# A change to a kernel

A Trainium2 kernel in Tile for eight cores. Each change is traced through the code before it is run; then its result is given, and at the end why.

## The inputs

From the reference program:

~~~python
kernel_name = 'mk_seq_postln_d1_jaxref_r4_a902ff'
_drawn_inputs = setup_float32
def setup_float32(seed: int=0):
    np.random.seed(seed)
    _w = jnp.asarray
    def _L0_attn_setup():
        import jax, jax.numpy as jnp
        import numpy as np
        DIM = 256
        N_HEADS = 16
        HEAD_DIM = DIM // N_HEADS
        SCALE = HEAD_DIM ** (-0.5)
        key = jax.random.key(0)
        k1, k2, k3 = jax.random.split(key, 3)
        x = jax.random.normal(k1, (4, 512, DIM), dtype=jnp.float32)
        w_qkv = jax.random.normal(k2, (DIM, 3 * DIM), dtype=jnp.float32) * DIM ** (-0.5)
        w_proj = jax.random.normal(k3, (DIM, DIM), dtype=jnp.float32) * DIM ** (-0.5)
        b_proj = jnp.zeros((DIM,), dtype=jnp.float32)
        return {'x': x, 'w_qkv': w_qkv, 'w_proj': w_proj, 'b_proj': b_proj}
    _L0_attn_in = _L0_attn_setup()
    def _L0_ffn_setup():
        import jax, jax.numpy as jnp
        import numpy as np
        B, C, D = (2, 512, 256)
        I = 512
        E, K = (8, 2)
        CF = 1.25
        key = jax.random.key(0)
        k1, k2, k3, k4 = jax.random.split(key, 4)
        scale = 0.02
        return {'hidden_states': jax.random.normal(k1, (B, C, D), jnp.float32), 'Wg': jax.random.normal(k2, (E, D), jnp.float32) * scale, 'W1': jax.random.normal(k3, (E, D, 2 * I), jnp.float32) * scale, 'W2': jax.random.normal(k4, (E, I, D), jnp.float32) * scale}
    _L0_ffn_in = _L0_ffn_setup()
    _d = {'L0_attn_x': _L0_attn_in['x'], 'L0_attn_w_qkv': _L0_attn_in['w_qkv'], 'L0_attn_w_proj': _L0_attn_in['w_proj'], 'L0_attn_b_proj': _L0_attn_in['b_proj'], 'L0_ffn_Wg': _L0_ffn_in['Wg'], 'L0_ffn_W1': _L0_ffn_in['W1'], 'L0_ffn_W2': _L0_ffn_in['W2']}
    _x0 = _d['L0_attn_x']
    _d['L0_attn_x'] = jax.random.normal(jax.random.fold_in(jax.random.key(0), 1), (32, 512, 256), dtype=_x0.dtype)
    del _x0
    return _d
def setup_float32(seed=0):
    import zlib
    import numpy as np
    out = dict(_drawn_inputs(seed))
    spreads = {'L0_attn_b_proj': (0.0, 0.1)}
    factors = {'L0_ffn_Wg': 3.652, 'L0_ffn_W1': 3.188, 'L0_ffn_W2': 3.181}
    for name, (base, spread) in spreads.items():
        noise = np.random.default_rng([zlib.crc32(name.encode()), seed]).standard_normal(out[name].shape)
        drawn = base * np.exp(spread * noise) if base else spread * noise
        out[name] = jnp.asarray(drawn.astype(out[name].dtype))
    for name, factor in factors.items():
        out[name] = (out[name] * factor).astype(out[name].dtype)
    return out
def setup_inputs():
    return {k: jnp.asarray(v).astype(jnp.bfloat16) for k, v in setup_float32(0).items()}
~~~

## The kernel

This version passes the check below.

~~~python
from concourse import mybir, bass
from concourse.bass import IndirectOffsetOnAxis
from concourse.ap import dram_disjoint_views
from concourse.libnrt import PhysicalAddress
from concourse.replica_groups import get_dma_mask_from_physical, logical_to_physical_core_id
BF = mybir.dt.bfloat16
F32 = mybir.dt.float32
I32 = mybir.dt.int32
U32 = mybir.dt.uint32
AF = mybir.ActivationFunctionType
ALU = mybir.AluOpType
AX = mybir.AxisListType
ET = mybir.EngineType
EPS = 1e-5
NB = 4
NT = 16
NU = 2
UB = NB // NU
UT = NT // NU
R = 512 * UB
R1 = R + 128
NJ = 2 * UT + 7
CAP = 5120
DEN_LO = 1e-24
DEN_HI = 1e33
JA = 6
HP = 400
SYNC = mybir.DependencyInfo(mybir.DependencyClass.Sync, mybir.DependencyReason.DATA)
NOSYNC = mybir.DependencyInfo(mybir.DependencyClass.NoSync, mybir.DependencyReason.DATA)
WHY = "the value is clamped or a count where it is made"
def input_shard_spec():
    return {"L0_attn_x": (("core_a", "core_b", "hbm"), None, None)}
def kernel(tc, ins, outs):
    nc = tc.nc
    x_d = ins["L0_attn_x"]
    wqkv_d = ins["L0_attn_w_qkv"]
    wp_d = ins["L0_attn_w_proj"]
    bp_d = ins["L0_attn_b_proj"]
    wg_d = ins["L0_ffn_Wg"]
    w1_d = ins["L0_ffn_W1"]
    w2_d = ins["L0_ffn_W2"]
    out = outs[0]
    from contextlib import ExitStack
    st = ExitStack()
    cp = st.enter_context(tc.sbuf_pool(name="const", bufs=1))
    ps = st.enter_context(tc.tile_pool(name="ps", bufs=1, space=bass.MemoryType.PSUM))
    dr = st.enter_context(tc.tile_pool(name="dr", bufs=1, space=bass.MemoryType.DRAM))
    def pm(shape, dt=F32):
        return ps.tile(shape, dt, tag="m", bufs=3, name="m")
    V, G, S, P = nc.vector, nc.gpsimd, nc.scalar, nc.tensor
    def rsqrt(out_, var, n, pool):
        hv = pool.tile([128, n], F32, name="hv", bufs=2)
        V.tensor_scalar(hv[:], var, EPS, None, op0=ALU.add)
        sh = pool.tile([128, n], I32, name="sh", bufs=2)
        V.tensor_scalar(sh[:], hv[:].bitcast(I32), 1, None, op0=ALU.arith_shift_right)
        V.tensor_scalar(hv[:], hv[:], -0.5, None, op0=ALU.mult)
        y = pool.tile([128, n], F32, name="yn", bufs=2)
        V.tensor_scalar(y[:].bitcast(I32), sh[:], -1.0, 1597463007.0, op0=ALU.mult, op1=ALU.add)
        for i in range(3):
            t = pool.tile([128, n], F32, name="tn", bufs=2)
            V.tensor_tensor(t[:], y[:], y[:], op=ALU.mult)
            V.tensor_tensor(t[:], t[:], hv[:], op=ALU.mult)
            V.scalar_tensor_tensor(y[:] if i < 2 else out_, t[:], 1.5, y[:], op0=ALU.add, op1=ALU.mult)
    x_sb = [cp.tile([128, 4, 256], BF, name=f"x_sb{b}") for b in range(NB)]
    def load_x(b):
        nc.sync.dma_start(out=x_sb[b][:], in_=x_d[b].rearrange("(t p) d -> p t d", p=128))
    load_x(0)
    wq_raw = cp.tile([128, 2, 768], BF, name="wq_raw")
    nc.scalar.dma_start(out=wq_raw[:], in_=wqkv_d.rearrange("(c p) f -> p c f", p=128))
    for b in range(1, NB):
        load_x(b)
    wp_pad = cp.tile([128, 4, 264], BF, name="wp_pad")
    G.memset(wp_pad[:], 0.0)
    wp_v = wp_d.rearrange("(m q a p r) d -> p q r m a d", m=2, q=2, a=2, p=2)
    wg_raw = cp.tile([8, 256], BF, name="wg_raw")
    brow = cp.tile([1, 8], BF, name="brow")
    bias = cp.tile([128, 256], BF, name="bias")
    bT = cp.tile([128, 2], BF, name="bT")
    for j in range(4):
        for m in range(2):
            nc.scalar.dma_start(out=wp_pad[32 * j:32 * j + 16, 2 * m:2 * m + 2, 0:256], in_=wp_v[j // 2][j % 2][:, m])
    nc.scalar.dma_start(out=wg_raw[:], in_=wg_d[:, :])
    nc.scalar.dma_start(out=bias[:], in_=bp_d[:].unsqueeze(0).to_broadcast([128, 256]))
    nc.scalar.dma_start(out=bT[:], in_=bp_d.rearrange("(c p) -> p c", p=128))
    ident = cp.tile([128, 128], BF, name="ident")
    G.memset(ident[:], 0.0)
    G.affine_select(out=ident[:], in_=ident[:], compare_op=ALU.not_equal, fill=1.0, base=0,
                    pattern=[[-1, 128]], channel_multiplier=1)
    hrow = cp.tile([128, 4], F32, name="hrow")
    for a in range(4):
        V.tensor_reduce(hrow[:, a:a + 1], ident[:].rearrange("p (j a r) -> p j a r", a=4, r=16)[:, :, a, :],
                        axis=AX.XY, op=ALU.add)
    v_aug = [cp.tile([128, 4, 16, 32], BF, name=f"v_aug{b}") for b in range(2)]
    for b in range(2):
        G.memset(v_aug[b][:], 1.0)
    upper = cp.tile([128, 128], BF, name="upper")
    G.memset(upper[:], 0.0)
    G.affine_select(out=upper[:], in_=upper[:], compare_op=ALU.is_ge, fill=1.0, base=0,
                    pattern=[[-1, 128]], channel_multiplier=1)
    ones = cp.tile([128, 128], BF, name="ones")
    V.memset(ones[:], 1.0)
    it = cp.tile([128, 8], I32, name="it")
    G.iota(it[:], pattern=[[-1, 8]], base=8, channel_multiplier=0)
    w8 = cp.tile([128, 8], F32, name="w8")
    V.tensor_copy(w8[:], it[:])
    er = cp.tile([128, 8], F32, name="er")
    V.tensor_scalar(er[:], w8[:], -float(R1), 8.0 * R1, op0=ALU.mult, op1=ALU.add)
    itj = cp.tile([1, NJ], I32, name="itj")
    G.iota(itj[:], pattern=[[1, NJ]], base=0, channel_multiplier=0)
    jt = cp.tile([1, NJ], F32, name="jt")
    V.tensor_copy(jt[:], itj[:])
    itr = cp.tile([128, 8, 8], I32, name="itr")
    G.iota(itr[:], pattern=[[1, 8], [-1, 8]], base=0, channel_multiplier=0)
    tri = cp.tile([128, 8, 8], F32, name="tri")
    V.tensor_scalar(tri[:], itr[:], 0.0, None, op0=ALU.is_gt)
    reset = cp.tile([128, 8, 4], F32, name="reset")
    V.memset(reset[:], 1.0)
    V.memset(reset[:, :, 0:1], 0.0)
    zero8 = cp.tile([128, 8], F32, name="zero8")
    V.memset(zero8[:], 0.0)
    zero = cp.tile([128, 256], BF, name="zero")
    V.memset(zero[:], 0.0)
    x1 = cp.tile([128, NT, 256], BF, name="x1")
    mv = cp.tile([128, NT, 2], F32, name="mv")
    rstd = cp.tile([128, NT], F32, name="rstd")
    lraw = cp.tile([128, NT, 8], F32, name="lraw")
    den = cp.tile([128, 8, 32], F32, name="den")
    oh = [cp.tile([128, NT, 8], F32, name=f"oh{k}") for k in range(2)]
    pos = cp.tile([128, NT, 8], F32, name="pos")
    gt = [cp.tile([128, NT], F32, name=f"gt{k}") for k in range(2)]
    cnt = [cp.tile([128, 8], F32, name=f"cnt{b}") for b in range(NB)]
    tb = [cp.tile([128, 8], F32, name=f"tb{u}") for u in range(NU)]
    wreg = [cp.tile([1, NJ], I32, name=f"wreg{u}") for u in range(NU)]
    rreg = [cp.tile([1, NJ], I32, name=f"rreg{u}") for u in range(NU)]
    hs = cp.tile([128, JA, 2, 512], BF, name="hs")
    wall = cp.tile([128, 8, 3072], BF, name="wall")
    wallf = wall[:].rearrange("p e f -> p (e f)")
    xs_d = [dr.tile([8 * R1 + 128, 256], BF, name=f"xs_d{u}") for u in range(NU)]
    ys_d = [dr.tile([NJ * 128, 256], BF, name=f"ys_d{u}") for u in range(NU)]
    for u in range(NU):
        nc.sync.dma_start(out=xs_d[u][8 * R1:, :], in_=zero[:])
    yviews = [dram_disjoint_views(ys_d[u], NJ) for u in range(NU)]
    wgT = cp.tile([128, 2, 8], BF, name="wgT")
    swg = cp.tile([128, 8], F32, name="swg")
    def setup_proj():
        for c in range(2):
            t = pm([128, 8], BF)
            P.transpose(t[:], wg_raw[:, 128 * c:128 * c + 128], ident[0:8, 0:8])
            V.tensor_copy(wgT[:, c, :], t[:])
        yield 500
        for g in range(4):
            t = pm([128, 2, 128], BF)
            for c in range(2):
                P.transpose(t[:, c, :], wp_pad[:, g, 128 * c:128 * c + 128], ident[:])
            wpT = ap.tile([128, 2, 128], BF, name="wpT", bufs=2)
            V.tensor_copy(wpT[:], t[:])
            yield 500
            t2 = pm([128, 8])
            for c in range(2):
                P.matmul(t2[:], lhsT=wpT[:, c, :], rhs=wgT[:, c, :], start=c == 0, stop=c == 1)
            V.tensor_copy(wp_pad[:, g, 256:264], t2[:])
        yield 500
        t = pm([1, 8])
        for c in range(2):
            P.matmul(t[:], lhsT=bT[:, c:c + 1], rhs=wgT[:, c, :], start=c == 0, stop=c == 1)
        V.tensor_copy(brow[:], t[:])
        t = pm([128, 8])
        for c in range(2):
            P.matmul(t[:], lhsT=ones[:], rhs=wgT[:, c, :], start=c == 0, stop=c == 1)
        V.tensor_copy(swg[:], t[:])
        yield 200
    chain = []
    def chained(i):
        if len(chain) >= 2:
            tc.add_manual_dep(i.ins, chain[-2].ins.name, SYNC, reason="small transfers stay quick")
        chain.append(i)
    def clear_xs(u, tag):
        er_ = rp.tile([1, 8], I32, name="crow", bufs=1)
        V.tensor_tensor(er_[:], er[0:1, :], cnt[u * UB + UB - 1][0:1, :], op=ALU.add)
        for r in nc.values_load_multi_w_load_instructions(er_[:], engines=[ET.SP], min_val=0, max_val=8 * R1 - 128,
                                                          skip_runtime_bounds_check_because=WHY)[1]:
            i = nc.sync.dma_start(out=xs_d[u][bass.ds(r, 128), :], in_=zero[:])
            key = f"scatter{u}{tag}"
            tc.declare_no_dep(i.ins, group=key, reason="no assignment has a slot there")
            tc.add_to_no_dep_group(key, i.ins)
    def load_expert(e):
        for dst, src in ((wall[:, e, 0:2048].rearrange("p (c f) -> p c f", c=2), w1_d[e].rearrange("(c p) f -> p c f", p=128)),
                         (wall[:, e, 2048:3072].rearrange("p (c d) -> p c d", c=4), w2_d[e].rearrange("(c p) d -> p c d", p=128))):
            chained(G.dma_start(out=dst, in_=src))
    T = {}
    def prep_items(b):
        def xt():
            xT = ap.tile([128, 2, 512], BF, name="xT", bufs=3)
            T["xT", b] = xT
            for c in range(2):
                t = pm([128, 512], BF)
                for k in range(4):
                    P.transpose(t[:, 128 * k:128 * k + 128], x_sb[b][:, k, 128 * c:128 * c + 128], ident[:])
                V.tensor_copy(xT[:, c, :], t[:])
                yield 512
        def v(k):
            xT = T["xT", b]
            t = pm([128, 2, 256])
            for s in range(2):
                for c in range(2):
                    P.matmul(t[:, s, :], lhsT=xT[:, c, 128 * (k + s):128 * (k + s) + 128], rhs=wq_raw[:, c, 512:768],
                             start=c == 0, stop=c == 1)
                    yield 256
            V.tensor_copy(v_aug[b % 2][:, k:k + 2, :, 0:16], t[:].rearrange("p s (h r) -> p s h r", r=16))
        def q(m):
            if m == 0:
                T["q", b] = ap.tile([128, 2, 512], BF, name="q", bufs=2)
            t = pm([128, 512])
            for c in range(2):
                P.matmul(t[:], lhsT=wq_raw[:, c, 128 * m:128 * m + 128], rhs=T["xT", b][:, c, :], start=c == 0, stop=c == 1)
                yield 512
            V.tensor_copy(T["q", b][:, m, :], t[:])
        def k(m):
            if m == 0:
                T["k", b] = ap.tile([128, 8, 512], BF, name="k", bufs=2)
            t = pm([128, 512])
            for c in range(2):
                P.matmul(t[:], lhsT=wq_raw[:, c, 256 + 128 * m:384 + 128 * m], rhs=T["xT", b][:, c, :], start=c == 0, stop=c == 1)
                yield 512
            kf = ap.tile([128, 512], BF, name="kf", bufs=2)
            V.tensor_copy(kf[:], t[:])
            for a in range(4):
                V.tensor_scalar(T["k", b][:, 4 * m + a, :], kf[:], hrow[:, a:a + 1], None, op0=ALU.mult)
        return dict(x=xt(), q0=q(0), k0=k(0), v0=v(0), v2=v(2), q1=q(1), k1=k(1))
    def prep_order(d):
        return [d[k] for k in ("x", "q0", "k0", "v0", "v2", "q1", "k1")]
    queue = []
    late = []
    def pump(cols):
        while queue and cols > 0:
            try:
                cols -= next(queue[0])
            except StopIteration:
                queue.pop(0)
    def drain():
        pump(1 << 30)
    def run(*gens):
        for g in gens:
            for _ in g:
                pass
    def prep_guard(b):
        xT = T["xT", b]
        indcol = ap.tile([128, 1], F32, name="indcol")
        V.tensor_reduce(indcol[:], ident[:].rearrange("p (j r) -> p j r", r=32)[:, :, 16], axis=AX.X, op=ALU.add)
        pads = []
        for i in range(2):
            dst = ap.tile([128, 8, 512], BF, name="k", bufs=2)
            for g in range(4):
                m, a = g // 2, g % 2
                w = ap.tile([128, 2, 4, 32], BF, name="wpad", bufs=1)
                V.memset(w[:], 0.0)
                for c in range(2):
                    for j in range(4):
                        h = 256 * i + 128 * m + 64 * (j % 2) + 32 * a + 16 * (j // 2)
                        V.tensor_copy(w[:, c, j, 0:16], wq_raw[:, c, h:h + 16])
                t = pm([128, 512])
                for c in range(2):
                    P.matmul(t[:], lhsT=w[:, c].rearrange("p j r -> p (j r)"), rhs=xT[:, c, :], start=c == 0, stop=c == 1)
                if i == 0:
                    V.tensor_copy(dst[:, g, :], t[:])
                else:
                    V.tensor_scalar(dst[:, g, :], t[:], indcol[:], None, op0=ALU.add)
            pads.append(dst)
        qT, kT = pads
        for qt in range(4):
            mx = ap.tile([128, 16], F32, name="mx", bufs=1)
            for h in range(16):
                g, j = h // 4, h % 4
                t = pm([128, 512])
                P.matmul(t[:], lhsT=qT[32 * j:32 * j + 32, g, 128 * qt:128 * qt + 128],
                         rhs=kT[32 * j:32 * j + 32, g, :], start=True, stop=True)
                V.tensor_reduce(mx[:, h:h + 1], t[:], axis=AX.X, op=ALU.max)
            mm = ap.tile([128, 16, 32], BF, name="mm", bufs=1)
            V.memset(mm[:], 0.0)
            V.tensor_scalar(mm[:, :, 16], mx[:], -1.0, None, op0=ALU.mult)
            t = pm([128, 4, 128], BF)
            for g in range(4):
                P.transpose(t[:, g, :], mm[:, 4 * g:4 * g + 4, :].rearrange("p j r -> p (j r)"), ident[:])
            V.tensor_tensor(qT[:, 0:4, 128 * qt:128 * qt + 128], qT[:, 0:4, 128 * qt:128 * qt + 128], t[:], op=ALU.add)
        T["q", b], T["k", b] = qT, kT
    def attention(b, plan, guard=False):
        pend = None
        def av_step(g, kc, es):
            if kc == 0:
                T["av"] = ps.tile([128, 512], F32, tag="av", bufs=1, name="av")
            av = T["av"]
            for j in range(4):
                P.matmul(av[32 * j:32 * j + 32, :], lhsT=v_aug[b % 2][:, kc, 8 * (g // 2) + 4 * (j % 2) + 2 * (g % 2) + j // 2, :],
                         rhs=es[j // 2][:, j % 2, :], start=kc == 0, stop=kc == 3)
            if kc == 3:
                a = ap.tile([128, 512], F32, name="avs", bufs=5)
                V.tensor_copy(a[:], av[:])
                if b == NB - 1 and g == 3:
                    normalise_here(b, g, a)
                elif b == NB - 1 and g == 2:
                    normalise(b, g, [a])
                elif g % 2 == 0:
                    T["a"] = a
                else:
                    normalise(b, g - 1, [T["a"], a])
        def normalise(b, g, aa):
            dd = dr.tile([8, 512], F32, name="dd", bufs=3)
            for i, a in enumerate(aa):
                nc.sync.dma_start(out=dd[4 * i:4 * i + 4, :], in_=a[16:128:32, :])
            T["dd"] = dd
            n = 64 * len(aa)
            dn = den[0:n, 2 * b + g // 2, :]
            nc.sync.dma_start(out=dn, in_=dd[0:4 * len(aa), :].rearrange("h (a f) -> (h a) f", f=32))
            def rest(after):
                rec = ap.tile([128, 32], F32, name="rec", bufs=3)
                i = V.reciprocal(rec[0:n, :], dn)
                if after is not None:
                    tc.add_manual_dep(i.ins, after.ins.name, NOSYNC, reason="the transfer takes a while")
                rd = dr.tile([8, 512], F32, name="rd", bufs=3)
                nc.sync.dma_start(out=rd[0:4 * len(aa), :].rearrange("h (a f) -> (h a) f", f=32), in_=rec[0:n, :])
                rb = ap.tile([128, 2, 512], F32, name="rb", bufs=1)
                for j in range(4):
                    nc.sync.dma_start(out=rb[32 * j:32 * j + 32, 0:len(aa), :],
                                      in_=rd[0:4 * len(aa), :].rearrange("(i j) q -> j i q", j=4)[j].unsqueeze(0).to_broadcast([32, len(aa), 512]))
                def scale(after):
                    for i, a in enumerate(aa):
                        oT = ap.tile([128, 512], BF, name="oT", bufs=6)
                        m = V.tensor_tensor(oT[:], a[:], rb[:, i, :], op=ALU.mult)
                        if after is not None:
                            tc.add_manual_dep(m.ins, after.ins.name, NOSYNC, reason="the transfer takes a while")
                        T["oT", b, g + i] = oT
                if guard:
                    scale(None)
                else:
                    late.append([4, scale])
            if guard:
                rest(None)
            else:
                late.append([4 if g == 2 and b < NB - 1 else 3, rest])
        def normalise_here(b, g, a):
            dd = T["dd"]
            nc.sync.dma_start(out=dd[4:8, :], in_=a[16:128:32, :])
            nc.sync.dma_start(out=den[64:128, 2 * b + 1, :], in_=dd[4:8, :].rearrange("h (a f) -> (h a) f", f=32))
            rf = pm([128, 512])
            V.stream_shuffle(rf[:], a[:], [16 + i % 16 for i in range(32)])
            for c in range(4):
                V.reciprocal(rf[:, 128 * c:128 * c + 128], rf[:, 128 * c:128 * c + 128])
            oT = ap.tile([128, 512], BF, name="oT", bufs=6)
            V.tensor_tensor(oT[:], a[:], rf[:], op=ALU.mult)
            T["oT", b, g] = oT
        steps = [(g, kc) for g in range(4) for kc in range(4)]
        def scores(g, kc, pr):
            with tc.high_priority(offset=HP):
                sc = ps.tile([128, 2, 512], F32, tag="sc", bufs=2, name="sc")
                for jj in range(2):
                    if guard:
                        rows, gq, gk = slice(32 * (2 * pr + jj), 32 * (2 * pr + jj) + 32), g, g
                    else:
                        rows, gq, gk = slice(64 * jj, 64 * jj + 64), g // 2, 2 * g + pr
                    qk = P.matmul(sc[:, jj, :], lhsT=T["k", b][rows, gk, 128 * kc:128 * kc + 128],
                             rhs=T["q", b][rows, gq, :], start=True, stop=True)
                e = ap.tile([128, 2, 512], BF, name="e", bufs=6)
                S.activation(e[:], sc[:], AF.Exp, scale=0.25)
            return e, qk
        for s, (g, kc) in enumerate(steps):
            queue.extend(plan.get(s, []))
            e0, _ = scores(g, kc, 0)
            pump(700)
            e1, qk = scores(g, kc, 1)
            for item in late:
                item[0] -= 1
            while late and late[0][0] == 0:
                late.pop(0)[1](qk)
            if pend:
                with tc.high_priority(offset=HP):
                    av_step(*pend)
            pend = (g, kc, [e0, e1])
            pump(400)
            if plan.get("drain") == s:
                drain()
        with tc.high_priority(offset=HP):
            av_step(*pend)
    def tail_items(b):
        def residual():
            xb = ap.tile([128, 4, 256], F32, name="xb", bufs=1)
            G.tensor_tensor(xb[:], x_sb[b][:], bias[:].unsqueeze(1).to_broadcast([128, 4, 256]), op=ALU.add)
            T["xb", b] = xb
            yield 0
        def proj(k):
            n = 4 * b + k
            xT = T["xT", b]
            y = pm([128, 264])
            for g in range(4):
                P.matmul(y[:], lhsT=T["oT", b, g][:, 128 * k:128 * k + 128], rhs=wp_pad[:, g, :], start=g == 0, stop=False)
                yield 264
            P.matmul(y[:, 256:264], lhsT=ones[0:1, :], rhs=brow[:], start=False, stop=False)
            for c in range(2):
                P.matmul(y[:, 256:264], lhsT=xT[:, c, 128 * k:128 * k + 128], rhs=wgT[:, c, :], start=False, stop=c == 1)
            yield 100
            z = ap.tile([128, 256], F32, name="z1", bufs=4)
            T["z1", n] = z
            V.tensor_tensor(z[:], y[:, 0:256], T["xb", b][:, k, :], op=ALU.add)
            V.tensor_copy(lraw[:, n, :], y[:, 256:264])
            bn = ap.tile([128, 6], F32, name="bn", bufs=4)
            V.bn_stats(bn[:], z[:])
            V.bn_aggr(mv[:, n, :], bn[:])
            if k == 3:
                sl = slice(4 * b, 4 * b + 4)
                rsqrt(rstd[:, sl], mv[:, sl, 1], 4, ap)
                for n in range(4 * b, 4 * b + 4):
                    V.tensor_scalar(x1[:, n, :], T["z1", n][:], mv[:, n, 0:1], rstd[:, n:n + 1], op0=ALU.subtract, op1=ALU.mult)
        return [residual()] + [proj(k) for k in range(4)]
    def bc(a, n=4):
        return a.unsqueeze(2).to_broadcast([128, n, 8])
    def bce(a, n=4):
        return a.unsqueeze(1).to_broadcast([128, n, 8])
    def t8(name, n=4):
        return rp.tile([128, n, 8], F32, name=name, bufs=1)
    def tn(name, n=4):
        return rp.tile([128, n], F32, name=name, bufs=1)
    def route(b, tag):
        it = route_(b, tag)
        while True:
            with tc.high_priority(offset=HP):
                try:
                    next(it)
                except StopIteration:
                    return
            yield 1 << 20
    def route_(b, tag):
        u, sl = b // UB, slice(4 * b, 4 * b + 4)
        lg = t8("lg")
        V.tensor_tensor(lg[:], bc(mv[:, sl, 0]), bce(swg[:]), op=ALU.mult)
        V.tensor_tensor(lg[:], lraw[:, sl, :], lg[:], op=ALU.subtract)
        V.tensor_tensor(lg[:], lg[:], bc(rstd[:, sl]), op=ALU.mult)
        top = []
        src = lg
        for k in range(2):
            m = tn(f"m{k}")
            V.tensor_reduce(m[:], src[:], axis=AX.X, op=ALU.max)
            eq = t8(f"eq{k}")
            V.tensor_tensor(eq[:], src[:], bc(m[:]), op=ALU.is_equal)
            V.tensor_tensor(eq[:], eq[:], bce(w8[:]), op=ALU.mult)
            c = tn(f"c{k}")
            V.tensor_reduce(c[:], eq[:], axis=AX.X, op=ALU.max)
            V.tensor_tensor(oh[k][:, sl, :], bce(w8[:]), bc(c[:]), op=ALU.is_equal)
            top.append(m)
            if k == 0:
                l2 = t8("l2")
                V.scalar_tensor_tensor(l2[:], oh[0][:, sl, :], -1e30, lg[:], op0=ALU.mult, op1=ALU.add)
                src = l2
        sel = rp.tile([128, 4, 8], BF, name="sel", bufs=1)
        V.tensor_tensor(sel[:], oh[0][:, sl, :], oh[1][:, sl, :], op=ALU.add)
        yield
        pre = pm([128, 2, 4, 8])
        P.matmul(pre[:, 0].rearrange("p t e -> p (t e)"), lhsT=upper[:], rhs=sel[:].rearrange("p t e -> p (t e)"), start=True, stop=True)
        P.matmul(pre[:, 1].rearrange("p t e -> p (t e)"), lhsT=ones[:], rhs=sel[:].rearrange("p t e -> p (t e)"), start=True, stop=True)
        totc = rp.tile([128, 8, 4], F32, name="totc", bufs=1)
        V.tensor_copy(totc[:], pre[:, 1].rearrange("p t e -> p e t"))
        cum = rp.tile([128, 8, 4], F32, name="cum", bufs=1)
        V.tensor_tensor_scan(cum[:].rearrange("p e t -> p (e t)"), reset[:].rearrange("p e t -> p (e t)"),
                             totc[:].rearrange("p e t -> p (e t)"), 0.0, op0=ALU.mult, op1=ALU.add)
        carry = zero8 if b % UB == 0 else cnt[b - 1]
        ps_ = pos[:, sl, :]
        V.tensor_tensor(ps_, cum[:].rearrange("p e t -> p t e"), totc[:].rearrange("p e t -> p t e"), op=ALU.subtract)
        V.tensor_tensor(ps_, ps_, pre[:, 0], op=ALU.add)
        V.tensor_tensor(ps_, ps_, bce(carry[:]), op=ALU.add)
        V.tensor_tensor(cnt[b][:], carry[:], cum[:, :, 3], op=ALU.add)
        slotf = t8("slotf")
        V.tensor_tensor(slotf[:], ps_, bce(er[:]), op=ALU.add)
        slots = []
        for k in range(2):
            w = t8(f"w{k}")
            V.tensor_tensor(w[:], slotf[:], oh[k][:, sl, :], op=ALU.mult)
            sf = tn(f"sf{k}")
            V.tensor_reduce(sf[:], w[:], axis=AX.X, op=ALU.add)
            si = rp.tile([128, 4], U32, name=f"si{k}", bufs=2)
            V.tensor_copy(si[:], sf[:])
            slots.append(si)
        for n in range(4):
            for k in range(2):
                i = G.indirect_dma_start(out=xs_d[u][:, :], out_offset=IndirectOffsetOnAxis(ap=slots[k][:, n:n + 1], axis=0),
                                         in_=x1[:, 4 * b + n, :], in_offset=None)
                key = f"scatter{u}{tag}"
                tc.declare_no_dep(i.ins, group=key, reason="every assignment has a slot of its own")
                tc.add_to_no_dep_group(key, i.ins)
        d = tn("d")
        V.tensor_tensor(d[:], top[1][:], top[0][:], op=ALU.subtract)
        th = tn("th")
        S.activation(th[:], d[:], AF.Tanh, scale=-0.5)
        V.tensor_scalar(gt[0][:, sl], th[:], 0.5, 0.5, op0=ALU.mult, op1=ALU.add)
        V.tensor_scalar(gt[1][:, sl], th[:], -0.5, 0.5, op0=ALU.mult, op1=ALU.add)
    def table(u, tag=""):
        clear_xs(u, tag)
        c = cnt[u * UB + UB - 1]
        ti = rp.tile([128, 8], I32, name="ti", bufs=1)
        V.tensor_scalar(ti[:], c[:], 127.0, None, op0=ALU.add)
        V.tensor_scalar(ti[:], ti[:], 7, None, op0=ALU.arith_shift_right)
        tf = rp.tile([128, 8], F32, name="tf", bufs=1)
        V.tensor_copy(tf[:], ti[:])
        tcum = rp.tile([128, 8], F32, name="tcum", bufs=1)
        V.tensor_tensor_scan(tcum[:], ones[:, 0:8], tf[:], 0.0, op0=ALU.mult, op1=ALU.add)
        ge = rp.tile([1, NJ, 8], F32, name="ge", bufs=1)
        V.tensor_tensor(ge[:], tcum[0:1, :].unsqueeze(1).to_broadcast([1, NJ, 8]),
                        jt[:].unsqueeze(2).to_broadcast([1, NJ, 8]), op=ALU.is_le)
        ef = rp.tile([1, NJ], F32, name="ef", bufs=1)
        V.tensor_reduce(ef[:], ge[:], axis=AX.X, op=ALU.add)
        V.tensor_scalar(ef[:], ef[:], 7.0, None, op0=ALU.min)
        V.tensor_scalar(wreg[u][:], ef[:], 3072.0, None, op0=ALU.mult)
        V.scalar_tensor_tensor(ef[:], ge[:, :, 7], 1000.0, ef[:], op0=ALU.mult, op1=ALU.add)
        V.tensor_tensor(ge[:], ge[:], tf[0:1, :].unsqueeze(1).to_broadcast([1, NJ, 8]), op=ALU.mult)
        bf = rp.tile([1, NJ], F32, name="bf", bufs=1)
        V.tensor_reduce(bf[:], ge[:], axis=AX.X, op=ALU.add)
        V.tensor_tensor(bf[:], jt[:], bf[:], op=ALU.subtract)
        V.tensor_scalar(bf[:], bf[:], 128.0, None, op0=ALU.mult)
        V.scalar_tensor_tensor(bf[:], ef[:], float(R1), bf[:], op0=ALU.mult, op1=ALU.add)
        V.tensor_scalar(rreg[u][:], bf[:], 8.0 * R1, None, op0=ALU.min)
        V.tensor_tensor(tb[u][:], tcum[:], tf[:], op=ALU.subtract)
        V.tensor_scalar(tb[u][:], tb[u][:], 128.0, None, op0=ALU.mult)
    def regs(t, j0, eng, hi):
        n = min(8, NJ - j0)
        return nc.values_load_multi_w_load_instructions(t[0:1, j0:j0 + n], engines=[eng], min_val=0, max_val=hi,
                                                        skip_runtime_bounds_check_because=WHY)[1]
    def moe_regs(u, what):
        pe, sp = [], []
        for j0 in range(0, NJ, 8):
            pe.extend(regs(wreg[u], j0, ET.PE, 7 * 3072))
            if what == "all":
                sp.extend(regs(rreg[u], j0, ET.SP, 8 * R1))
        return pe, sp
    def moe1a(u, j, rg):
        with tc.high_priority(offset=60):
            xg = rp.tile([128, 256], BF, name="xg", bufs=6)
            nc.sync.dma_start(out=xg[:], in_=xs_d[u][bass.ds(rg[1][j], 128), :])
            t = pm([128, 2, 128], BF)
            for c in range(2):
                P.transpose(t[:, c, :], xg[:, 128 * c:128 * c + 128], ident[:])
            xgT = rp.tile([128, 2, 128], BF, name="xgT", bufs=4)
            V.tensor_copy(xgT[:], t[:])
        T["xgT", u, j] = xgT
    def moe1b(u, j, rg, direct):
        pe, xgT = rg[0], T["xgT", u, j]
        if direct:
            h = ps.tile([128, 2, 512], F32, tag="sc", bufs=2, name="h")
            hh = [h[:, 0, :], h[:, 1, :]]
        else:
            hh = [pm([128, 512])[:] for i in range(2)]
        for i in range(2):
            for c in range(2):
                P.matmul(hh[i], lhsT=xgT[:, c, :], rhs=wallf[:, bass.ds(pe[j] + (c * 1024 + i * 512), 512)],
                         start=c == 0, stop=c == 1)
                yield 512
        if direct:
            gl = rp.tile([128, 512], BF, name="gl", bufs=2)
            S.activation(gl[:], hh[0], AF.Gelu)
            hm = rp.tile([128, 512], BF, name="hm", bufs=3)
            V.tensor_tensor(hm[:], gl[:], hh[1], op=ALU.mult)
            T["hm", u, j] = hm[:]
        else:
            for i in range(2):
                V.tensor_copy(hs[:, j, i, :], hh[i])
            T["hm", u, j] = hs[:, j, 0, :]
    def gelus():
        S.activation(hs[:, :, 0, :], hs[:, :, 0, :], AF.Gelu)
        for j in range(JA):
            V.tensor_tensor(hs[:, j, 0, :], hs[:, j, 0, :], hs[:, j, 1, :], op=ALU.mult)
    def moe2a(u, j):
        t = pm([128, 4, 128], BF)
        for c in range(4):
            P.transpose(t[:, c, :], T["hm", u, j][:, 128 * c:128 * c + 128], ident[:])
        hT = rp.tile([128, 4, 128], BF, name="hT", bufs=3)
        S.copy(hT[:], t[:])
        T["hT", u, j] = hT
    def moe2b(u, j, rg):
        pe, hT = rg[0], T["hT", u, j]
        y = pm([128, 256])
        for c in range(4):
            P.matmul(y[:], lhsT=hT[:, c, :], rhs=wallf[:, bass.ds(pe[j] + (2048 + c * 256), 256)], start=c == 0, stop=c == 3)
        ysb = rp.tile([128, 256], BF, name="ysb", bufs=4)
        S.copy(ysb[:], y[:])
        nc.sync.dma_start(out=yviews[u][j][128 * j:128 * j + 128, :], in_=ysb[:])
    def early(u, rg, n):
        for j in range(n):
            for i in range(3 if j == 0 else 1):
                jj = i if j == 0 else j + 2
                if jj < n:
                    moe1a(u, jj, rg())
                    yield 256
            yield from moe1b(u, j, rg(), False)
    def pipeline(work, rg, at={}):
        full = [w for w in work if not w[2]]
        for u, j, _ in full[:2]:
            moe1a(u, j, rg[u])
        nxt = 2
        for i in range(len(work) + 2):
            for f in at.get(i, []):
                f()
            if i < len(work) and not work[i][2]:
                if nxt < len(full):
                    moe1a(full[nxt][0], full[nxt][1], rg[full[nxt][0]])
                    nxt += 1
                run(moe1b(work[i][0], work[i][1], rg[work[i][0]], True))
            if 1 <= i <= len(work):
                moe2a(*work[i - 1][:2])
            if i >= 2:
                u, j, _ = work[i - 2]
                moe2b(u, j, rg[u])
    for e in range(8):
        load_expert(e)
    rp = st.enter_context(tc.sbuf_pool(name="rp", bufs=1))
    man = st.enter_context(tc.manual_schedule(engines={ET.PE}))
    with tc.sbuf_pool(name="ap", bufs=1) as ap:
        pr = [prep_items(b) for b in range(NB)]
        rt = [route(b, "") for b in range(NB)]
        rgs = {}
        def do(f):
            f()
            yield 0
        def names(b, *keys):
            return [pr[b][k] for k in keys]
        def part(g):
            try:
                yield next(g) and 1
            except StopIteration:
                pass
        def plan(**kw):
            p = {}
            for d in kw.pop("more", []):
                for k, v in d.items():
                    p.setdefault(k, []).extend(v)
            for k, v in kw.items():
                k = int(k[1:]) if k[0] == "w" else k
                if k == "drain":
                    p[k] = v
                else:
                    p[k] = p.get(k, []) + v
            return p
        def rg0():
            rgs[0] = moe_regs(0, "all")
        run(*names(0, "x", "q0", "k0"))
        moe = early(0, lambda: rgs[0], JA)
        def some(g, n):
            for _ in range(n):
                c = next(g, None)
                if c is None:
                    return
                yield c
        def settle(b):
            run(*prep_order(pr[b]))
        attention(0, plan(w0=names(0, "v0", "v2"), drain=0, w1=names(0, "q1", "k1"), w3=[setup_proj()],
                          w6=list(prep_order(pr[1]))))
        settle(1)
        attention(1, plan(w0=list(prep_order(pr[2])), w9=tail_items(0), w14=[part(rt[0])]))
        settle(2)
        attention(2, plan(w0=names(3, "x", "q0"), w2=[part(rt[0])] + names(3, "k0", "v0", "v2", "q1", "k1"), w9=tail_items(1),
                          w13=[part(rt[1])]))
        settle(3)
        attention(3, plan(w0=[part(rt[1]), do(lambda: table(0))], w9=tail_items(2), w11=[do(rg0), moe], w13=[part(rt[2])]))
        run(part(rt[2]))
        while late:
            late.pop(0)[1](None)
        b1 = rp.tile([128, 2], F32, name="b1")
        dall = den[:].rearrange("p a f -> p (a f)")
        V.tensor_reduce(b1[:, 0:1], dall, axis=AX.X, op=ALU.max)
        V.tensor_reduce(b1[:, 1:2], dall, axis=AX.X, op=ALU.min)
        b2 = rp.tile([128, 2], F32, name="b2")
        V.tensor_scalar(b2[:, 0:1], b1[:, 0:1], DEN_HI, None, op0=ALU.is_gt)
        V.tensor_scalar(b2[:, 1:2], b1[:, 1:2], DEN_LO, None, op0=ALU.is_lt)
        bad = rp.tile([128, 1], BF, name="bad")
        V.tensor_tensor(bad[:], b2[:, 0:1], b2[:, 1:2], op=ALU.add)
        drain()
        run(*tail_items(3))
        fp = pm([1, 1])
        P.matmul(fp[:], lhsT=bad[:], rhs=ones[:, 0:1], start=True, stop=True)
        fi = rp.tile([1, 1], I32, name="fi")
        V.tensor_copy(fi[:], fp[:])
        _, (flag,) = nc.values_load_multi_w_load_instructions(fi[:], min_val=0, max_val=1024, skip_runtime_bounds_check_because=WHY)
        with tc.If(flag > 0):
            for b in range(NB):
                d = prep_items(b)
                run(d["x"], d["v0"], d["v2"])
                prep_guard(b)
                attention(b, {}, True)
                run(*tail_items(b))
                if b < NB - 1:
                    run(route(b, "x"))
            table(0, "x")
            rgx = moe_regs(0, "all")
            run(early(0, lambda: rgx, JA))
    mp = st.enter_context(tc.sbuf_pool(name="mp", bufs=1))
    call = mp.tile([128, 8, 8], F32, name="call")
    prev = mp.tile([128, NU, 8], F32, name="prev")
    def exchange():
        ctot = mp.tile([128, 8], F32, name="ctot")
        V.tensor_tensor(ctot[:], cnt[UB - 1][:], cnt[NB - 1][:], op=ALU.add)
        with tc.collective(replica_groups=[list(range(8))], shared_outs=[call[:]], sems=1) as cc:
            (recv,) = cc.sems
            inc = cc.remote_dma_broadcast_einops(call[:], ctot[:], remote_sem=recv, repeat="R p f -> S p R f")
            cc.wait_inc(recv, inc, acquire=[call[:]])
        pid = V.partition_id()
        lower = mp.tile([128, 8, 8], F32, name="lower")
        V.tensor_tensor(lower[:], call[:].rearrange("p r e -> p e r"),
                        tri[:, bass.ds(pid, 1), :].to_broadcast([128, 8, 8]), op=ALU.mult)
        V.tensor_reduce(prev[:, 0, :], lower[:], axis=AX.X, op=ALU.add)
        V.tensor_tensor(prev[:, 1, :], prev[:, 0, :], cnt[UB - 1][:], op=ALU.add)
    gsl = {}
    def gather_slots(u):
        sl = slice(UT * u, UT * u + UT)
        yrow = mp.tile([128, UT, 8], F32, name="yrow", bufs=1)
        V.tensor_tensor(yrow[:], pos[:, sl, :], bce(tb[u][:], UT), op=ALU.add)
        for k in range(2):
            w = mp.tile([128, UT, 8], F32, name="gw", bufs=2)
            V.tensor_tensor(w[:], yrow[:], oh[k][:, sl, :], op=ALU.mult)
            sf = mp.tile([128, UT], F32, name="gsf", bufs=2)
            V.tensor_reduce(sf[:], w[:], axis=AX.X, op=ALU.add)
            si = mp.tile([128, UT], U32, name=f"gs{k}", bufs=2)
            V.tensor_copy(si[:], sf[:])
            gsl[u, k] = si
    def gates(u):
        sl = slice(UT * u, UT * u + UT)
        kp = mp.tile([128, UT, 8], F32, name="kp", bufs=1)
        V.tensor_tensor(kp[:], pos[:, sl, :], bce(prev[:, u, :], UT), op=ALU.add)
        V.tensor_scalar(kp[:], kp[:], float(CAP), None, op0=ALU.is_lt)
        for k in range(2):
            w = mp.tile([128, UT, 8], F32, name="gw", bufs=2)
            V.tensor_tensor(w[:], kp[:], oh[k][:, sl, :], op=ALU.mult)
            sf = mp.tile([128, UT], F32, name="gsf", bufs=2)
            V.tensor_reduce(sf[:], w[:], axis=AX.X, op=ALU.add)
            V.tensor_tensor(gt[k][:, sl], gt[k][:, sl], sf[:], op=ALU.mult)
    fin = mp.tile([128, NT, 256], BF, name="fin")
    def combine(u, n0, w=4):
        zs, mv2 = [], mp.tile([128, w, 2], F32, name="mv2", bufs=2)
        for i in range(w):
            n = UT * u + n0 + i
            r = []
            for k in range(2):
                rk = mp.tile([128, 256], BF, name=f"r{k}", bufs=8)
                G.indirect_dma_start(out=rk[:], out_offset=None, in_=ys_d[u][:, :],
                                     in_offset=IndirectOffsetOnAxis(ap=gsl[u, k][:, n0 + i:n0 + i + 1], axis=0))
                r.append(rk)
            z = mp.tile([128, 256], F32, name="z", bufs=6)
            V.scalar_tensor_tensor(z[:], r[0][:], gt[0][:, n:n + 1], x1[:, n, :], op0=ALU.mult, op1=ALU.add)
            V.scalar_tensor_tensor(z[:], r[1][:], gt[1][:, n:n + 1], z[:], op0=ALU.mult, op1=ALU.add)
            bn = mp.tile([128, 6], F32, name="bn2", bufs=4)
            V.bn_stats(bn[:], z[:])
            V.bn_aggr(mv2[:, i, :], bn[:])
            zs.append(z)
        rr2 = mp.tile([128, w], F32, name="rr2", bufs=2)
        rsqrt(rr2[:], mv2[:, :, 1], w, mp)
        for i in range(w):
            V.tensor_scalar(fin[:, UT * u + n0 + i, :], zs[i][:], mv2[:, i, 0:1], rr2[:, i:i + 1], op0=ALU.subtract, op1=ALU.mult)
    ev = mp.tile([128, 8, NT, 256], BF, name="ev")
    def ship(cc, pieces):
        outv = [out[4 * r:4 * r + 4].rearrange("b (t p) d -> p (b t) d", p=128) for r in range(8)]
        for arm in tc.SwitchCoreId([ET.Pool, ET.SP], n=256):
            r, base = arm.logical % 8, arm.logical - arm.logical % 8
            phys = [logical_to_physical_core_id(base + i, arm.node_id_4) for i in range(8)]
            to = PhysicalAddress.from_phys(phys[0], node_id=arm.node_id_4)
            masks = [0] + [get_dma_mask_from_physical(phys[i], phys[0]) for i in range(1, 8)]
            assert phys[r] == arm.pa.phys
            if r == 0:
                cc.wait_entry_barrier(synchronizes=[ev[:]])
            for t, w, sem in pieces:
                if r:
                    cc.remote_dma(ev[:, r, t:t + w, :].rearrange("p t d -> p (t d)"),
                                  fin[:, t:t + w, :].rearrange("p t d -> p (t d)"), remote_sem=sem,
                                  pid=to.pnc, routing_id=to.rid, dma_engine_mask=masks[r])
                else:
                    nc.sync.dma_start(out=outv[0][:, t:t + w, :], in_=fin[:, t:t + w, :])
                    cc.wait_inc(sem, sum(bin(m).count("1") for m in masks), acquire=[ev[:, :, t:t + w, :]])
                    for i in range(1, 8):
                        nc.sync.dma_start(out=outv[i][:, t:t + w, :], in_=ev[:, i, t:t + w, :])
    rg = {0: moe_regs(0, "all")}
    gelus()
    def rg1():
        rg[1] = moe_regs(1, "all")
    work = [(0, j, False) for j in range(JA, NJ)] + [(0, j, True) for j in range(JA)] + [(1, j, False) for j in range(NJ)]
    at = {0: [lambda: run(part(rt[3]))], 4: [lambda: run(part(rt[3])), lambda: table(1)],
          9: [exchange, lambda: gather_slots(0), lambda: gates(0), lambda: gather_slots(1), lambda: gates(1)], NJ - JA - 4: [rg1]}
    for i in range(2):
        at[NJ + 4 + 6 * i] = [lambda i=i: combine(0, 4 * i)]
    pipeline(work, rg, at)
    with tc.collective(replica_groups=[list(range(8))], shared_outs=[ev[:]], sems=6) as cc:
        ship(cc, [(0, 4, cc.sems[0]), (4, 4, cc.sems[1])])
        combine(1, 0)
        combine(1, 4)
        ship(cc, [(8 + 2 * i, 2, cc.sems[2 + i]) for i in range(4)])
    st.close()
~~~

## The check

Each version is built for the chip and then run in the instruction-level simulator with its race detector on. The run must end, and the outputs must be finite and agree with the reference within bounds. A version can fail by a data race, a semaphore race, a deadlock, NaN or inf, wrong values, a read of memory that it has not written, or a refusal by the build. The simulator fills memory that was never written with NaN and refuses most reads of bytes that still belong to an earlier tile. Tile gives a tile its slot at its first write; tiles of one tag take their slots in the order in which the code first writes them, while other ready work may be reordered; a deadlock over slots is found when the kernel is built.

## Change 1, to the kernel above

~~~diff
--- before.py
+++ after.py
@@ -187,10 +187,12 @@
         for dst, src in ((wall[:, e, 0:2048].rearrange("p (c f) -> p c f", c=2), w1_d[e].rearrange("(c p) f -> p c f", p=128)),
                          (wall[:, e, 2048:3072].rearrange("p (c d) -> p c d", c=4), w2_d[e].rearrange("(c p) d -> p c d", p=128))):
             chained(G.dma_start(out=dst, in_=src))
-    T = {}
+    T = {"guard": False}
+    def few(n, g):
+        return g if T["guard"] else n
     def prep_items(b):
         def xt():
-            xT = ap.tile([128, 2, 512], BF, name="xT", bufs=3)
+            xT = ap.tile([128, 2, 512], BF, name="xT", bufs=few(3, 1))
             T["xT", b] = xT
             for c in range(2):
                 t = pm([128, 512], BF)
@@ -222,7 +224,7 @@
             for c in range(2):
                 P.matmul(t[:], lhsT=wq_raw[:, c, 256 + 128 * m:384 + 128 * m], rhs=T["xT", b][:, c, :], start=c == 0, stop=c == 1)
                 yield 512
-            kf = ap.tile([128, 512], BF, name="kf", bufs=2)
+            kf = ap.tile([128, 512], BF, name="kf", bufs=few(2, 1))
             V.tensor_copy(kf[:], t[:])
             for a in range(4):
                 V.tensor_scalar(T["k", b][:, 4 * m + a, :], kf[:], hrow[:, a:a + 1], None, op0=ALU.mult)
@@ -293,7 +295,7 @@
                 P.matmul(av[32 * j:32 * j + 32, :], lhsT=v_aug[b % 2][:, kc, 8 * (g // 2) + 4 * (j % 2) + 2 * (g % 2) + j // 2, :],
                          rhs=es[j // 2][:, j % 2, :], start=kc == 0, stop=kc == 3)
             if kc == 3:
-                a = ap.tile([128, 512], F32, name="avs", bufs=5)
+                a = ap.tile([128, 512], F32, name="avs", bufs=few(5, 3))
                 V.tensor_copy(a[:], av[:])
                 if b == NB - 1 and g == 3:
                     normalise_here(b, g, a)
@@ -312,7 +314,7 @@
             dn = den[0:n, 2 * b + g // 2, :]
             nc.sync.dma_start(out=dn, in_=dd[0:4 * len(aa), :].rearrange("h (a f) -> (h a) f", f=32))
             def rest(after):
-                rec = ap.tile([128, 32], F32, name="rec", bufs=3)
+                rec = ap.tile([128, 32], F32, name="rec", bufs=few(3, 1))
                 i = V.reciprocal(rec[0:n, :], dn)
                 if after is not None:
                     tc.add_manual_dep(i.ins, after.ins.name, NOSYNC, reason="the transfer takes a while")
@@ -324,7 +326,7 @@
                                       in_=rd[0:4 * len(aa), :].rearrange("(i j) q -> j i q", j=4)[j].unsqueeze(0).to_broadcast([32, len(aa), 512]))
                 def scale(after):
                     for i, a in enumerate(aa):
-                        oT = ap.tile([128, 512], BF, name="oT", bufs=6)
+                        oT = ap.tile([128, 512], BF, name="oT", bufs=few(6, 4))
                         m = V.tensor_tensor(oT[:], a[:], rb[:, i, :], op=ALU.mult)
                         if after is not None:
                             tc.add_manual_dep(m.ins, after.ins.name, NOSYNC, reason="the transfer takes a while")
@@ -345,7 +347,7 @@
             V.stream_shuffle(rf[:], a[:], [16 + i % 16 for i in range(32)])
             for c in range(4):
                 V.reciprocal(rf[:, 128 * c:128 * c + 128], rf[:, 128 * c:128 * c + 128])
-            oT = ap.tile([128, 512], BF, name="oT", bufs=6)
+            oT = ap.tile([128, 512], BF, name="oT", bufs=few(6, 4))
             V.tensor_tensor(oT[:], a[:], rf[:], op=ALU.mult)
             T["oT", b, g] = oT
         steps = [(g, kc) for g in range(4) for kc in range(4)]
@@ -359,7 +361,7 @@
                         rows, gq, gk = slice(64 * jj, 64 * jj + 64), g // 2, 2 * g + pr
                     qk = P.matmul(sc[:, jj, :], lhsT=T["k", b][rows, gk, 128 * kc:128 * kc + 128],
                              rhs=T["q", b][rows, gq, :], start=True, stop=True)
-                e = ap.tile([128, 2, 512], BF, name="e", bufs=6)
+                e = ap.tile([128, 2, 512], BF, name="e", bufs=few(6, 4))
                 S.activation(e[:], sc[:], AF.Exp, scale=0.25)
             return e, qk
         for s, (g, kc) in enumerate(steps):
@@ -666,40 +668,27 @@
         b2 = rp.tile([128, 2], F32, name="b2")
         V.tensor_scalar(b2[:, 0:1], b1[:, 0:1], DEN_HI, None, op0=ALU.is_gt)
         V.tensor_scalar(b2[:, 1:2], b1[:, 1:2], DEN_LO, None, op0=ALU.is_lt)
-        bad = rp.tile([128, 1], BF, name="bad")
+        bad = cp.tile([128, 1], BF, name="bad")
         V.tensor_tensor(bad[:], b2[:, 0:1], b2[:, 1:2], op=ALU.add)
         drain()
         run(*tail_items(3))
-        fp = pm([1, 1])
-        P.matmul(fp[:], lhsT=bad[:], rhs=ones[:, 0:1], start=True, stop=True)
-        fi = rp.tile([1, 1], I32, name="fi")
-        V.tensor_copy(fi[:], fp[:])
-        _, (flag,) = nc.values_load_multi_w_load_instructions(fi[:], min_val=0, max_val=1024, skip_runtime_bounds_check_because=WHY)
-        with tc.If(flag > 0):
-            for b in range(NB):
-                d = prep_items(b)
-                run(d["x"], d["v0"], d["v2"])
-                prep_guard(b)
-                attention(b, {}, True)
-                run(*tail_items(b))
-                if b < NB - 1:
-                    run(route(b, "x"))
-            table(0, "x")
-            rgx = moe_regs(0, "all")
-            run(early(0, lambda: rgx, JA))
     mp = st.enter_context(tc.sbuf_pool(name="mp", bufs=1))
-    call = mp.tile([128, 8, 8], F32, name="call")
+    call = mp.tile([128, 8, 9], F32, name="call")
+    ctot = mp.tile([128, 9], F32, name="ctot")
     prev = mp.tile([128, NU, 8], F32, name="prev")
+    def any_bad():
+        fp = pm([128, 1])
+        P.matmul(fp[:], lhsT=ones[:], rhs=bad[:], start=True, stop=True)
+        V.tensor_copy(ctot[:, 8:9], fp[:])
     def exchange():
-        ctot = mp.tile([128, 8], F32, name="ctot")
-        V.tensor_tensor(ctot[:], cnt[UB - 1][:], cnt[NB - 1][:], op=ALU.add)
+        V.tensor_tensor(ctot[:, 0:8], cnt[UB - 1][:], cnt[NB - 1][:], op=ALU.add)
         with tc.collective(replica_groups=[list(range(8))], shared_outs=[call[:]], sems=1) as cc:
             (recv,) = cc.sems
             inc = cc.remote_dma_broadcast_einops(call[:], ctot[:], remote_sem=recv, repeat="R p f -> S p R f")
             cc.wait_inc(recv, inc, acquire=[call[:]])
         pid = V.partition_id()
         lower = mp.tile([128, 8, 8], F32, name="lower")
-        V.tensor_tensor(lower[:], call[:].rearrange("p r e -> p e r"),
+        V.tensor_tensor(lower[:], call[:, :, 0:8].rearrange("p r e -> p e r"),
                         tri[:, bass.ds(pid, 1), :].to_broadcast([128, 8, 8]), op=ALU.mult)
         V.tensor_reduce(prev[:, 0, :], lower[:], axis=AX.X, op=ALU.add)
         V.tensor_tensor(prev[:, 1, :], prev[:, 0, :], cnt[UB - 1][:], op=ALU.add)
@@ -749,7 +738,6 @@
         rsqrt(rr2[:], mv2[:, :, 1], w, mp)
         for i in range(w):
             V.tensor_scalar(fin[:, UT * u + n0 + i, :], zs[i][:], mv2[:, i, 0:1], rr2[:, i:i + 1], op0=ALU.subtract, op1=ALU.mult)
-    ev = mp.tile([128, 8, NT, 256], BF, name="ev")
     def ship(cc, pieces):
         outv = [out[4 * r:4 * r + 4].rearrange("b (t p) d -> p (b t) d", p=128) for r in range(8)]
         for arm in tc.SwitchCoreId([ET.Pool, ET.SP], n=256):
@@ -775,11 +763,38 @@
     def rg1():
         rg[1] = moe_regs(1, "all")
     work = [(0, j, False) for j in range(JA, NJ)] + [(0, j, True) for j in range(JA)] + [(1, j, False) for j in range(NJ)]
-    at = {0: [lambda: run(part(rt[3]))], 4: [lambda: run(part(rt[3])), lambda: table(1)],
+    at = {0: [lambda: run(part(rt[3]))], 4: [lambda: run(part(rt[3])), lambda: table(1), any_bad],
           9: [exchange, lambda: gather_slots(0), lambda: gates(0), lambda: gather_slots(1), lambda: gates(1)], NJ - JA - 4: [rg1]}
     for i in range(2):
         at[NJ + 4 + 6 * i] = [lambda i=i: combine(0, 4 * i)]
     pipeline(work, rg, at)
+    gf = mp.tile([1, 1], F32, name="gf")
+    V.tensor_reduce(gf[:], call[0:1, :, 8], axis=AX.X, op=ALU.add)
+    fi = mp.tile([1, 1], I32, name="fi")
+    V.tensor_copy(fi[:], gf[:])
+    _, (flag,) = nc.values_load_multi_w_load_instructions(fi[:], min_val=0, max_val=1024, skip_runtime_bounds_check_because=WHY)
+    with tc.If(flag > 0):
+        T["guard"] = True
+        with tc.sbuf_pool(name="apx", bufs=1) as ap:
+            for b in range(NB):
+                d = prep_items(b)
+                run(d["x"], d["v0"], d["v2"])
+                prep_guard(b)
+                attention(b, {}, True)
+                run(*tail_items(b))
+                run(route(b, "x"))
+        table(0, "x")
+        table(1, "x")
+        rgx = {u: moe_regs(u, "all") for u in range(NU)}
+        pipeline([(u, j, False) for u in range(NU) for j in range(NJ)], rgx)
+        exchange()
+        for u in range(NU):
+            gather_slots(u)
+            gates(u)
+        for n in range(0, UT, 4):
+            combine(0, n)
+    ep = st.enter_context(tc.sbuf_pool(name="ep", bufs=1))
+    ev = ep.tile([128, 8, NT, 256], BF, name="ev")
     with tc.collective(replica_groups=[list(range(8))], shared_outs=[ev[:]], sems=6) as cc:
         ship(cc, [(0, 4, cc.sems[0]), (4, 4, cc.sems[1])])
         combine(1, 0)
~~~

### Trace

1. Diff in order.
- `T = {"guard": False}`, `few(n, g)`: guard-time buffer counts for tags xT, kf, avs, rec, oT, e.
- `bad` moves from `rp` to `cp`; the flag matmul, `fi` and the `tc.If` leave the `ap` block.
- `call` becomes [128,8,9]; `ctot` becomes one [128,9] tile; `any_bad` fills column 8 through a PSUM "m" tile.
- `exchange` writes `ctot[:, 0:8]`; `lower` reads `call[:, :, 0:8]`.
- `ev` moves from `mp` to a new pool `ep`.
- `any_bad` is placed at trip 4.
- After `pipeline`: `gf`, `fi`, `flag`, then an `If` with pool `apx`, four guarded batches, both tables, a full pipeline, `exchange`, `gather_slots`, `gates`, `combine(0, ...)`.

2. Do the guard counts hold up in program order? `xT` with 1: batch b's last reader is `proj(3)`, traced before batch b+1's `xt`. `e` with 4: step s makes e0 and e1 while `pend` holds two more, four live, and `av_step(*pend)` frees two before step s+1. `avs` with 3: at most two wait for `normalise`, which under the guard runs `rest(None)` and `scale(None)` on the spot. `oT` with 4: g=0..3, all read by that batch's `proj`. `rec` with 1 is read by the `rd` transfer before the next pair. The counts suffice. `kf` is not reached, since the guard skips `q` and `k`.

3. Does `ap` resolve inside the helpers? `with tc.sbuf_pool(name="apx", bufs=1) as ap` rebinds the kernel's local `ap`, which the closures read at call time. They see `apx`.

4. Space. `apx`: k 16 KiB, e 8, avs 6, xT 2, rb 4, oT 4, xb 4, z1 4, mm 1, wpad 0.5, and small ones: about 50 KiB. `ev` is 8·16·256·2 = 64 KiB and opens after `apx` closes, so the peak above `mp` stays at 64 KiB. The tiles of `mp` grow only by `call`'s 32 bytes, `ctot`'s 4 and two scalars, before padding.

5. Is `any_bad` legal? lhsT is `ones` [128,128] bf16, rhs is `bad` [128,1] bf16, output [128,1] F32 in one bank. VectorE copies from PSUM to SBUF `ctot[:, 8:9]`. `bad` is written by `V.tensor_tensor(bad[:], ...)` earlier. The "m" tile is read at once, so its slot returns. Trip 4 comes before trip 9, so column 8 is filled before the broadcast, and `ctot[:, 0:8]` is filled in `exchange` itself. All nine columns have a writer.

6. Broadcast shape: `"R p f -> S p R f"` puts [128,9] at `call[:, R, :]`; rank R covers bytes 36R to 36R+35, with no overlap between ranks. `cc.wait_inc(..., acquire=[call[:]])` precedes the readers. `gf` reduces `call[0:1, :, 8]`, eight F32 values, to [1,1]. With healthy denominators `bad` is 0 everywhere, so `flag` is 0 on every core. The drawn inputs give scaled scores of moderate size; sums of 512 exponentials lie far inside 1e-24 to 1e33. The `If` body is built but not executed. The flag is the same on all cores, so the collective in the body would be entered by all or none.

7. Registers: `rgx` loads 23 values per unit on PE and on SP, 46 live on each at the start of the guarded pipeline. In the main pipeline `rg1` is loaded at trip 13, when fewer of unit 0's are still needed. The register limit is not printed, and the Trainium skill does not say; this remains a residual risk of refusal. How the builder treats a collective inside an `If` is likewise not shown.

8. What does the code after the `If` read, and was it written when the body is skipped? `combine(1, 0)` and `combine(1, 4)` read `x1`, `gt`, `ys_d[1]` and `gsl[1, k]`. The first two are single `cp` tiles, with the same handle before and inside the body. `ys_d[1]` is a single DRAM tile. `fin` is one `mp` tile.

9. `gsl` is different. It is a Python dict, and `gather_slots` contains `si = mp.tile([128, UT], U32, name=f"gs{k}", bufs=2)` followed by `gsl[u, k] = si`. Call by call, for k=0:
- trip 9, `gather_slots(0)`: first tile of tag gs0, stored in `gsl[0, 0]`;
- trip 9, `gather_slots(1)`: second tile, stored in `gsl[1, 0]`;
- `If` body, u=0: third tile, replaces `gsl[0, 0]`;
- `If` body, u=1: fourth tile, replaces `gsl[1, 0]`.
Tracing runs the body in Python whatever the runtime flag is, so the dict holds the third and fourth tiles afterwards.

10. Which tiles do the later gathers use? `combine(0, 0)` and `combine(0, 4)` at trips 27 and 33 are traced before the `If` and use the first tile. `combine(1, 0)` after the `If` uses `IndirectOffsetOnAxis(ap=gsl[u, k][:, n0 + i:n0 + i + 1], axis=0)` with u=1: the fourth tile. Its only write is `V.tensor_copy(si[:], sf[:])` inside the body, which is skipped at flag 0. The second tile, which holds the right rows, has no reader at all. `combine(1, ...)` never sees it.

11. Could the fourth tile sit on the second's bytes and save the run? The tag has two slots. With strict rotation, the fourth tile takes the second's slot and the old numbers would physically be there. The second tile, having no reader, may be released right after its write, so the third might instead take that slot. In either case the tile being read was never written on the executed path, and the bytes belong to an earlier tile; the check refuses such a read. Were it let through with the other slot, unit 1 would gather with unit 0's row numbers and give wrong values.

12. Same question for other handles rebound in the body: `T["xT", b]`, `T["oT", b, g]`, `T["hm", u, j]` are not read after it; `rg` is separate from `rgx`; `prev`, `call`, `cnt`, `tb`, `pos` and `oh` keep their tiles. `ev` over `apx`'s space is received only under the later collective, whose `shared_outs=[ev[:]]` and `wait_entry_barrier` name it. Only `gsl` is affected.

13. Weighing. The certain fault is the `gsl` rebinding: on the ordinary path the first gather of `combine(1, 0)` takes its offsets from a tile written only in a skipped branch. Behind it stand a possible build refusal (registers, or a collective in an `If`) and wrong values if the stale read were tolerated. The forecast is a refused read of bytes that still belong to an earlier tile.

Verdict before the run: it reads memory that it has not written, or goes out of bounds (chance of passing: 14 in 100).

### Result

The version read memory that it had not written, or went out of bounds.

~~~text
concourse.bass_interp.WorkerFailure: Worker process crashed during simulation: 1 (exit code 1), 2 (exit code 1), 3 (exit code 1), 4 (exit code 1), 5 (exit code 1), 6 (exit code 1), 7 (exit code 1), 8 (exit code 1)
Worker 1 raised RuntimeError: Attempt to read data for sbuf tensor gs0_9283 (id: 1458) accessed memory that's potentially conflicting with
- gs0_2914 (line 705, id: 488)
(The other workers' errors are in this exception's `raised`, and on stderr.)
~~~

## Trying a fix

Steps 9 to 11 found it: `gs0_9283` is the body's u=1 tile, which `combine(1, 0)` reads although the skipped body alone writes it; `gs0_2914`, made at line 705, is an earlier tile on those bytes. A repair can keep one tile per `(u, k)`.

~~~diff
--- before.py
+++ after.py
@@ -703,7 +703,7 @@
             sf = mp.tile([128, UT], F32, name="gsf", bufs=2)
             V.tensor_reduce(sf[:], w[:], axis=AX.X, op=ALU.add)
-            si = mp.tile([128, UT], U32, name=f"gs{k}", bufs=2)
-            V.tensor_copy(si[:], sf[:])
-            gsl[u, k] = si
+            if (u, k) not in gsl:
+                gsl[u, k] = mp.tile([128, UT], U32, name=f"gs{k}", bufs=2)
+            V.tensor_copy(gsl[u, k][:], sf[:])
     def gates(u):
         sl = slice(UT * u, UT * u + UT)
~~~

Each tag now has two tiles for its two slots, one per unit. Trip 9 writes both, the body may rewrite them, and `combine(1, ...)` reads the handle written on either path, so no slot changes hands. Space stays the same. The failed run already got through the build, which speaks against a register refusal. The remaining risk is a race in the final `ship`, where `ev` now shares bytes with `apx`, or one reported only at the end. Chance of passing: 84 in 100.

The patched version passed the check.

The pass confirms that one tile per `(u, k)`, written in place, is valid after the skipped body, and the feared race in `ship` did not appear. It cures the fault, adds no order on the ordinary path and keeps the whole change. The guarded body likely did not execute, so its arithmetic is untested; the patched version was not run on a chip.

## Why change 1 failed

The check's statement decides it: most reads of bytes that still belong to an earlier tile are refused, and this one was. In the passing kernel the lines were safe because `gather_slots` ran once per unit, outside any `If`.

A chip's result is undecided (not run): if the tile read lies on the second tile's bytes, the right rows remain; on the first's, unit 1 gathers from `ys_d[1]` at unit 0's row numbers.

The trace in hindsight. The forecast was right. Steps 9 and 10 decided it: four calls under a two-slot tag, with the dict left holding the two tiles written only in the skipped body. Recounted and holding: trips 9, 13, 27 and 33, 23 values per unit, 46 in all for the guarded pipeline, 49.5 KiB for the tiles of `apx` that step 4 names, 64 KiB for `ev`.

The failing version reached simulation, so step 7's doubts about registers and a collective inside an `If` are settled for the build. The patched version keeps those lines and passed. Step 6's size of the denominators was an estimate; a refused read of a tile written in the branch fits a skipped body. Step 11's early release of the second tile was a guess, and the printed names do not show which slot was taken.

To carry over. When a conditional body calls a helper that allocates a tile and stores its handle in a Python dict or any other name that outlives the body, check which handle the code after the join holds, and whether that tile is written on the path that skips the body.
